# A change to a kernel

A Trainium2 kernel in raw Bass for eight cores. Each change is traced through the code before it is run; then its result is given, and at the end why.

## The inputs

The reference program's inputs, by name, type and shape, before any split over the cores:

~~~text
L0_attn_x: float32 [4, 4096, 1024]
L0_attn_ln1_w: float32 [1024]
L0_attn_ln1_b: float32 [1024]
L0_attn_qkv_w: float32 [3072, 1024]
L0_attn_qkv_b: float32 [3072]
L0_attn_proj_w: float32 [1024, 1024]
L0_attn_proj_b: float32 [1024]
L0_attn_ln2_w: float32 [1024]
L0_attn_ln2_b: float32 [1024]
L0_attn_fc1_w: float32 [4096, 1024]
L0_attn_fc1_b: float32 [4096]
L0_attn_fc2_w: float32 [1024, 4096]
L0_attn_fc2_b: float32 [1024]
L0_ffn_w1: float32 [8, 1024, 512]
L0_ffn_b1: float32 [8, 512]
L0_ffn_w2: float32 [8, 512, 1024]
L0_ffn_b2: float32 [8, 1024]
L0_ffn_centroids: float32 [8, 1024]
L0_ffn_w_route: float32 [8, 1024]
L0_c: float32 [4, 1024]
L0_wmod: float32 [1024, 6144]
~~~

## The kernel

This version passes the check below. Parts that the changes do not touch are left out, as marked.

~~~python
import numpy as np
import ml_dtypes
import concourse.bass as bass
import concourse.mybir as mybir
from concourse.bass_utils import run_bass_kernel_spmd
F32 = mybir.dt.float32
BF16 = mybir.dt.bfloat16
I32 = mybir.dt.int32
U32 = mybir.dt.uint32
AF = mybir.ActivationFunctionType
ALU = mybir.AluOpType
AX = mybir.AxisListType
ts = bass.ts
D = 1024
NT = 16
HEADS = 16
WIN = 384
DFF = 4096
NEXP = 8
DEXP = 512
EPS = 1e-5
QSCALE = 0.125
PARTS = (11, 5)
SLOTS = (29, 17)
NSTEP = NT * 8
def plan():
# ... lines 27 to 31 left out
    for t in range(NT):
        g, r = divmod(t, 4)
        G = g + 1
# ... lines 35 to 95 left out
ON_ACT = ("K", "Q", "V", "Z", "HV")
PLAN = plan()
UNITS = [u for s in range(-1, NSTEP + 1) for u in PLAN[s]]
assert len(set(UNITS)) == len(UNITS)
INDEX = {u: i for i, u in enumerate(UNITS)}
NTH = {}
# ... lines 102 to 124 left out
ROOT = roots()
STEP = {}
# ... lines 127 to 129 left out
def order():
    lead = SLOTS[0] - SLOTS[1]
    out = [(0, s) for s in range(lead)]
    for s in range(SLOTS[1]):
        out += [(1, s), (0, lead + s)]
    return out
def part_of(t):
    return 0 if t < PARTS[0] else 1
def place(t):
    return t + 1 if t < PARTS[0] else t - PARTS[0] + 1
ITEMS = order()
class Chain:
    def __init__(self, e, sem):
        self.e, self.sem, self.n = e, sem, 0
    def sig(self, inst):
        inst.then_inc(self.sem, 1)
        self.n += 1
    def wait(self):
        self.e.wait_ge(self.sem, self.n)
def slots_of(t):
    return [x % 8 for x in range(max(t - 1, 0), t + 2)]
def runs_of(t):
    out = []
    for j, s in enumerate(slots_of(t)):
        if out and s == out[-1][1] + out[-1][2]:
            out[-1][2] += 1
        else:
            out.append([j, s, 1])
    return out
def build_program():
    nc = bass.Bass("TRN2", target_bir_lowering=False, detect_race_conditions=False)
    def din(name, shape, dtype=F32):
        return nc.dram_tensor(name, list(shape), dtype, kind="ExternalInput").ap()
    x_in = din("x_in", [(NT + 1) * 128, D])
# ... lines 164 to 183 left out
    def scr(name, shape, dtype=F32):
        return nc.dram_tensor(name, list(shape), dtype, kind="Internal").ap()
    s_h = scr("s_h", [NT, 128, D])
    s_x1 = scr("s_x1", [NT, 128, D])
# ... lines 188 to 191 left out
    s_w1 = scr("s_w1", [NEXP, 128, 8 * DEXP], BF16)
    s_w2 = scr("s_w2", [NEXP, 128, 4 * D], BF16)
    s_mod = scr("s_mod", [1, 4 * D])
    y_out = [nc.dram_tensor(f"y{q}", [(PARTS[q] + 1) * 128, D], F32, kind="ExternalOutput").ap()
             for q in range(2)]
    sem = nc.alloc_semaphore
    def sems(*names):
        return [sem(n) for n in names]
    base = (nc.sbuf_base + 31) & ~31
    top = {"at": base}
    def put(name, shape, dtype, at=None):
        size = int(np.prod(shape[1:])) * (2 if dtype == BF16 else 4)
        if at is None:
            at = (top["at"] + 31) & ~31
            top["at"] = at + size
        assert at % 32 == 0 and at + size <= nc.sbuf_top, (name, at, size)
        return nc.alloc_sbuf_tensor_at(name, list(shape), dtype, offset=at).ap()
    def room(size):
        at = (top["at"] + 31) & ~31
        top["at"] = at + size
        assert top["at"] <= nc.sbuf_top, top
        return at
    KB = 1024
# ... lines 215 to 231 left out
    bst, mv, rs = ({k: [stat[:, 16 * (2 * j + i) + c0:16 * (2 * j + i) + c1] for i in range(2)]
                    for j, k in enumerate("xhys")} for c0, c1 in ((0, 12), (12, 14), (14, 16)))
# ... lines 234 to 256 left out
    F1 = room(64 * KB)
    ms_at, wk_at, wv_at, wq_at = F1, F1 + 16 * KB, F1 + 32 * KB, F1 + 48 * KB
    G1 = room(40 * KB)
    R2 = room(64 * KB)
# ... lines 261 to 299 left out
    banks = [nc.alloc_psum_tensor(f"bank{i}", [128, 512], F32) for i in range(8)]
    def bf(i):
        return banks[i].ap()
    def bb(i):
        return banks[i].bitcast(BF16).ap()
    def c3(ap, n):
        return ap.rearrange("p (c w) -> p c w", c=n)
    dve_ch, act_ch = sems("dve_ch", "act_ch")
# ... lines 308 to 326 left out
    def wait_unit(e, u):
        e.wait_ge(fevA if u[0] in ON_ACT else fevD, NTH[u])
    def wait_bank(e, i):
        if i >= 2:
            wait_unit(e, UNITS[i - 2])
    def sp_att(e):
        e.dma_start(smalls, smalls_in).then_inc(ldsm, 16)
        e.dma_start(ident_bf, ident_bf_in).then_inc(ld0, 16)
        for t in range(3):
            e.dma_start(xh[t], x_in[ts(t, 128), :]).then_inc(ldx[t], 16)
        e.dma_start(ident32, ident32_in).then_inc(ld0, 16)
        e.dma_start(cent, cent_in).then_inc(ld0, 16)
# ... lines 339 to 349 left out
        def prep(tau):
            if tau < NT:
                e.wait_ge(hrdy, tau + 1)
                e.dma_start(s_h[tau, :, :], xh[tau % 3]).then_inc(sth[tau % 3], 16)
            if tau + 3 <= NT:
                e.wait_ge(nrd, tau + 1)
                e.wait_ge(sth[tau % 3], 16 * (tau // 3 + 1))
                e.dma_start(xh[tau % 3], x_in[ts(tau + 3, 128), :]).then_inc(ldx[tau % 3], 16)
        def h_again(t):
            e.wait_ge(sth[t % 3], 16 * (t // 3 + 1))
            if t >= 2:
                e.wait_ge(stx1[t % 2], 16 * (t // 2))
                e.wait_ge(n2rd, t - 1)
            e.dma_start(hre[t % 2], s_h[t, :, :]).then_inc(ldh[t % 2], 16)
# ... lines 364 to 367 left out
        for t in range(NT + 1):
            if t >= 1:
                wait_unit(e, ("P", t - 1, 1))
                e.dma_start(s_x1[t - 1, :, :], hre[(t - 1) % 2]).then_inc(stx1[(t - 1) % 2], 16)
            if 2 <= t <= 9:
                wait_unit(e, ("M", t - 2, 0))
# ... lines 374 to 390 left out
        def cols(w, width, c0, n):
            return bass.AP(w.tensor, c0, [[width, 128], [128 * width, 8], [1, n]])
# ... lines 393 to 400 left out
        def mod_piece(n):
            if n >= 2:
                e.wait_ge(fmm, INDEX[("M", n - 2, 0)] + 1)
            e.dma_start(mst[n % 2], cols(wmod, 6 * D, 2 * D + n * 512, 512)).then_inc(ldmp[n % 2], 16)
        def fc1_block(b):
            e.dma_start(fc1w[:, b], cols(wfc1T, DFF, b * 512, 512)).then_inc(ldf1s[b], 16)
# ... lines 407 to 438 left out
    def pe_unit(e, u):
        kind, a, b = u
        i = INDEX[u]
        F = 6 + i % 2
# ... lines 443 to 523 left out
    def wait_pT(e, s):
        e.wait_ge(pteD if s % 2 == 0 else pteA, s // 2 + 1)
    def pe_ptrans(e, s):
        t = s // 8
        e.wait_ge(exd, 2 * s + 2)
        if s >= 1:
            wait_pT(e, s - 1)
        for x in range(2):
            for j in range(len(slots_of(t))):
                tr = e.transpose(bb(3)[:, ts(3 * x + j, 128)], Pb[s % 2][:, x, ts(j, 128)], ident_bf)
        tr.then_inc(ptm, 1)
# ... lines 535 to 576 left out
    def dve_unit(e, ch, u):
        kind, a, b = u
        i = INDEX[u]
        F = 6 + i % 2
# ... lines 581 to 609 left out
    def dve_stats(e, ch, k, t, X):
        e.bn_stats(bst[k][t % 2][:, 0:6], X[:, 0:512])
        ch.sig(e.bn_stats(bst[k][t % 2][:, 6:12], X[:, 512:1024]))
    def dve_aggr(e, ch, k, t):
        ch.wait()
        e.bn_aggr(mv[k][t % 2], bst[k][t % 2]).then_inc(rqs, 1)
        e.wait_ge(rqs, ROOT[k, t])
    def dve_shift(e, k, t):
        r = rs[k][t % 2]
        e.wait_ge(rqd, ROOT[k, t])
        return e.scalar_tensor_tensor(r[:, 1:2], mv[k][t % 2][:, 0:1], -1.0, r[:, 0:1],
                                      ALU.mult, ALU.mult)
    def pool_root(e, k, t):
        v = rs[k][t % 2][:, 1:2]
        e.wait_ge(rqs, ROOT[k, t])
        e.tensor_scalar(v, mv[k][t % 2][:, 1:2], EPS, None, ALU.add).then_inc(veps, 1)
        e.wait_ge(veps, STEP[k, t])
        e.tensor_tensor(rs[k][t % 2][:, 0:1], v, halves[:, 0:1], ALU.pow).then_inc(rqd, 1)
    def dve_prep(e, ch, tau, piece):
        X = xh[tau % 3]
# ... lines 630 to 650 left out
    def dve_ln2(e, ch, t, piece):
        if piece == 0:
            e.wait_ge(fevD, NTH[("P", t, 1)])
            dve_stats(e, ch, "y", t, hre[t % 2])
        elif piece == 1:
            if t >= 2:
                e.wait_ge(n2rd, t - 1)
            dve_aggr(e, ch, "y", t)
        else:
            dve_shift(e, "y", t).then_inc(n2st, 1)
    def dve_max(e, s):
        w = 128 * len(slots_of(s // 8))
        for x in range(2):
            i = 2 * s + x
            e.wait_ge(scm, i + 1)
            if i >= 8:
                e.wait_ge(exd, i - 7)
            e.tensor_reduce(nm[:, i % 8:i % 8 + 1], bf(i % 3)[:, 0:w], AX.X, ALU.min
                            ).then_inc(mxs, 1)
    def pT_views(s):
        w = 128 * len(slots_of(s // 8))
        return c3(pT[s % 2], 2)[:, :, 0:w], c3(bb(3)[:, 0:768], 2)[:, :, 0:w]
    def dve_ptcopy(e, s):
        e.wait_ge(ptm, s + 1)
        if s >= 2:
            e.wait_ge(avm, s - 1)
        dst, src = pT_views(s)
        e.tensor_copy(dst, src).then_inc(pteD, 1)
    def dve_norm(e, ch, q):
        t, r = divmod(q, 4)
        e.wait_ge(avm, 2 * q + 2)
        av = bf(4 + q % 2)[:, 0:260].rearrange("p (h w) -> p h w", h=4)
        ch.sig(e.reciprocal(rc.rearrange("p (h w) -> p h w", h=4), av[:, :, 64:65]))
        ch.wait()
        if t >= 2:
            e.wait_ge(fmm, INDEX[("A", t - 2, 0)] + 1)
        rb = bass.AP(rc.tensor, rc.offset, [[rc.ap[0][0], 128], [1, 4], [0, 64]])
        e.tensor_tensor(c3(ao[t % 2][:, ts(r, 256)], 4), av[:, :, 0:64], rb, ALU.mult
                        ).then_inc(nrm, 1)
    def dve_att(e, ch):
# ... lines 691 to 697 left out
        e.wait_ge(crepr, 1)
        cb = bass.AP(c_bf.tensor, c_bf.offset, [[c_bf.ap[0][0], 128], [1, 8], [0, 128]])
        e.tensor_copy(crep, cb).then_inc(crepr, 1)
        e.tensor_scalar(qb8, qkvb[:, 0:8], -QSCALE, None, ALU.mult)
        e.wait_ge(ld0, LD0)
        e.tensor_copy(c3(rt_bf, 8)[:, :, 8:16], c3(wr_st, 8))
        e.tensor_copy(fc2b_bf, fc2b32[32:33, :])
        e.tensor_copy(vb_bf, qkvb[:, 16:24]).then_inc(smr, 1)
# ... lines 706 to 709 left out
        for x in range(2):
            op = e.tensor_scalar(rep_c[:, ts(x, 512)], bf(2 + x), 1.0, None, ALU.add)
        op.then_inc(modr, 1)
        e.wait_ge(modr, 1)
# ... lines 714 to 728 left out
        for s in range(NSTEP):
            t, p = divmod(s, 8)
            if s + 1 < NSTEP:
                dve_max(e, s + 1)
            if s >= 1 and (s - 1) % 2 == 0:
                dve_ptcopy(e, s - 1)
            for u in PLAN[s]:
                if u[0] not in ON_ACT:
                    dve_unit(e, ch, u)
            if p < 6 and t + 8 <= NT:
                dve_prep(e, ch, t + 8, p)
            if t >= 1 and p >= 5:
                dve_ln2(e, ch, t - 1, p - 5)
            if p % 2 == 0 and s >= 2:
                dve_norm(e, ch, s // 2 - 1)
        dve_norm(e, ch, NSTEP // 2 - 1)
    def dve_cent(e, ch):
        e.wait_ge(cenr, 1)
        e.engine_nop().then_inc(rqs, 1)
        e.wait_ge(rqd, ROOT["c", 0])
        ch.sig(e.reciprocal(css[:, 1:2], css[:, 1:2]))
        ch.wait()
        e.tensor_scalar(cnorm_bf, cent, css[:, 1:2], None, ALU.mult).then_inc(cenr, 1)
    def act_unit(e, u):
        kind, a, b = u
        i = INDEX[u]
        F = 6 + i % 2
# ... lines 756 to 761 left out
        elif kind == "V" or kind == "HV":
            t, n = (a, b) if kind == "V" else (NT, a)
            dst = vS[:, t % 8, :].rearrange("p (h w) -> p h w", h=HEADS)[:, 8 * n:8 * n + 8, 0:64]
            op = e.activation(dst, c3(bf(F), 8), AF.Copy)
        else:
            for c in range(2):
# ... lines 768 to 773 left out
    def act_n(e, tau):
        e.wait_ge(nst, tau + 1)
        if 4 <= tau < NT:
            e.wait_ge(fmm, INDEX[("T", tau // 4 - 1, 3)] + 1)
        r = rs["h"][tau % 2]
        e.activation(nn[tau % 4] if tau < NT else nnh, xh[tau % 3], AF.Identity,
                     scale=r[:, 0:1], bias=r[:, 1:2]).then_inc(nrd, 1)
    def act_n2(e, t):
        e.wait_ge(n2st, t + 1)
        if t >= 4:
            e.wait_ge(fmm, INDEX[("Z", t // 4 - 1, 3)] + 1)
        r = rs["y"][t % 2]
        e.activation(n2[t % 4], hre[t % 2], AF.Identity, scale=r[:, 0:1], bias=r[:, 1:2]
                     ).then_inc(n2rd, 1)
    def act_softmax(e, s):
        w = 128 * len(slots_of(s // 8))
        if s >= 2:
            e.wait_ge(ptm, s - 1)
        for x in range(2):
            i = 2 * s + x
            e.wait_ge(mxs, i + 1)
            e.activation(Pb[s % 2][:, x, 0:w], bf(i % 3)[:, 0:w], AF.Exp,
                         bias=nm[:, i % 8:i % 8 + 1], scale=-1.0).then_inc(exd, 1)
    def act_ptcopy(e, s):
        e.wait_ge(ptm, s + 1)
        if s >= 2:
            e.wait_ge(avm, s - 1)
        dst, src = pT_views(s)
        e.activation(dst, src, AF.Copy).then_inc(pteA, 1)
    def act_att(e):
        e.wait_ge(ldsm, 16)
# ... lines 805 to 809 left out
        units = [u for u in PLAN[-1] if u[0] in ON_ACT]
        for n, u in enumerate(units):
            act_unit(e, u)
            if n % 5 == 4 and n // 5 < 4:
                act_n(e, 4 + n // 5)
        act_softmax(e, 0)
        for s in range(NSTEP):
            t, p = divmod(s, 8)
            if s >= 1 and (s - 1) % 2 == 1:
                act_ptcopy(e, s - 1)
            if s + 1 < NSTEP:
                act_softmax(e, s + 1)
            for u in PLAN[s]:
                if u[0] in ON_ACT:
                    act_unit(e, u)
            if p == 6 and t + 8 <= NT:
                act_n(e, t + 8)
            if p == 0 and t >= 2:
                act_n2(e, t - 2)
        act_ptcopy(e, NSTEP - 1)
    gT = put("gT", [128, 32, 512], BF16, G1)
    rep_gb = put("rep_gb", [128, D], F32, G1 + 32 * KB)
    gtmp = put("gtmp", [128, D], F32, G1 + 36 * KB)
    fc2w = put("fc2w", [128, 32, D], BF16, R2)
    xr = put("xr", [128, D], F32, R3)
    rep_g = put("rep_g", [128, D], F32, R3 + 4 * KB)
    rep_sb = put("rep_sb", [128, D], F32, R3 + 8 * KB)
    rep_cb = put("rep_cb", [128, D], F32, R3 + 12 * KB)
    h2bf = [put(f"h2bf{i}", [128, D], BF16, R3 + (16 + 2 * i) * KB) for i in range(2)]
    h2T = put("h2T", [128, D], BF16, R3 + 20 * KB)
    x1r = [put(f"x1r{i}", [128, D], F32, R3 + (22 + 4 * i) * KB) for i in range(2)]
    w1_bf = put("w1_bf", [128, NEXP, 8 * DEXP], BF16, F1)
    w2_bf = put("w2_bf", [128, NEXP, 4 * D], BF16, R2)
    yv = [put(f"yv{i}", [128, D], F32, (G1 + 4 * i * KB) if i < 4 else (R3 + (4 * i - 12) * KB))
          for i in range(6)]
    b2_bf = put("b2_bf", [NEXP, D], BF16, G1 + 16 * KB)
    xT = [put("xT0", [128, D], BF16, R3 + 30 * KB), put("xT1", [128, D], BF16, G1 + 18 * KB)]
    trash = put("trash", [128, D], BF16, G1 + 20 * KB)
    hx = [put(f"hx{i}", [128, D], BF16, G1 + k * KB) for i, k in enumerate((36, 38, 22, 24))]
    gX = [put(f"gX{i}", [128, DEXP], BF16, G1 + (26 + i) * KB) for i in range(2)]
    gXT = [put(f"gXT{i}", [128, DEXP], BF16, G1 + (28 + i) * KB) for i in range(2)]
    big = [put(f"big{q}", [128, SLOTS[q] * 8], F32, at) for q, at in
           enumerate((R3 + 30 * KB, G1 + 30 * KB))]
    lrow = [put(f"lrow{q}", [SLOTS[q], 256], F32, at + KB) for q, at in
            enumerate((R3 + 30 * KB, G1 + 30 * KB))]
    RB = 7
    ldf2s = [sem(f"ldf2_{i}") for i in range(8)]
    ldw1 = [sem(f"ldw1_{i}") for i in range(NEXP)]
    ldw2 = [sem(f"ldw2_{i}") for i in range(NEXP)]
    ldrg, ldrs, ldxr, ldgb, ldb1, ldb2 = sems("ldrg", "ldrs", "ldxr", "ldgb", "ldb1", "ldb2")
    ldx1 = sems("ldx1_0", "ldx1_1")
    f1m, gel, f2m, f2e, gready, s2r, h2r, h2sq, h2tr, h2ev, lgm, lge = sems(
        "f1m", "gel", "f2m", "f2e", "gready", "s2r", "h2r", "h2sq", "h2tr", "h2ev", "lgm", "lge")
    mrd, posm, posr, recr, cntm, tblr, eidr, ltm, lstr, ldl, gbr = sems(
        "mrd", "posm", "posr", "recr", "cntm", "tblr", "eidr", "ltm", "lstr", "ldl", "gbr")
    scs = sems("scs0", "scs1")
    sts2 = sems("sts2_0", "sts2_1")
    sth2 = sems("sth2_0", "sth2_1")
    ldhx = [sem(f"ldhx{i}") for i in range(4)]
    adds = [sem(f"adds{i}") for i in range(6)]
    xtr, xte, selr, e1m, gee, gtr, gte, e2m, yev = sems(
        "xtr", "xte", "selr", "e1m", "gee", "gtr", "gte", "e2m", "yev")
    def sp_mlp(e):
        e.wait_ge(stm, 16 * 8)
        e.wait_ge(stx1[1], 16 * 8)
        e.wait_ge(n2rd, NT)
        e.dma_start(rep_g, bass.AP(s_mod.tensor, 0, [[0, 128], [1, D]])).then_inc(ldrg, 16)
        e.wait_ge(stz, 16 * 4)
        e.dma_start(rep_sb, bass.AP(s_mod.tensor, D, [[0, 128], [1, D]])).then_inc(ldrs, 16)
        e.dma_start(rep_cb, bass.AP(s_mod.tensor, 2 * D, [[0, 128], [1, D]])).then_inc(ldrs, 16)
        e.wait_ge(stx1[0], 16 * 8)
        def store_y(t):
            e.wait_ge(s2r, t + 1)
            e.dma_start(y_out[part_of(t)][ts(place(t), 128), :], x1r[t % 2]).then_inc(sts2[t % 2], 16)
        def store_h2(t):
            e.wait_ge(h2r, t + 1)
            e.dma_start(s_h2[part_of(t)][ts(place(t), 128), :], h2bf[t % 2]).then_inc(sth2[t % 2], 16)
        for t in range(NT):
            g, lt = divmod(t, 4)
            if t == 1:
                e.wait_ge(gready, 1)
            if t >= 2:
                store_y(t - 2)
                e.wait_ge(sts2[t % 2], 16 * (t // 2))
            e.dma_start(x1r[t % 2], s_x1[t, :, :]).then_inc(ldx1[t % 2], 16)
            if t >= 1:
                store_h2(t - 1)
            e.dma_start(xr, x_in[ts(t, 128), :]).then_inc(ldxr, 16)
            if lt == 0:
                e.wait_ge(f1m, 32 * (g + 1))
                if g < 3:
                    e.dma_start(zT.rearrange("p c w -> p (c w)"), s_zT[g + 1]).then_inc(ldz, 16)
                else:
                    e.dma_start(rep_gb, bass.AP(s_mod.tensor, 3 * D, [[0, 128], [1, D]])
                                ).then_inc(ldgb, 16)
        store_y(NT - 2)
        e.wait_ge(ldb1, 32)
        e.wait_ge(f2m, 2 * NT)
        e.dma_start(b2_bf, s_b2).then_inc(ldb2, 16)
        store_y(NT - 1)
        store_h2(NT - 1)
    def pool_scatter(e, t):
        e.wait_ge(recr, t + 1)
        if t == 0:
            e.wait_ge(ldum, 96)
        for c in range(2):
            e.indirect_dma_start(s_list[part_of(t)],
                                 bass.IndirectOffsetOnAxis(idx2[t % 2][:, c:c + 1], 0),
                                 rec[t % 2][:, 2 * c:2 * c + 2], None).then_inc(scs[t % 2], 16)
    def pool_power(e, k, t):
        e.wait_ge(rqs, ROOT[k, t])
        if k == "r":
            e.tensor_tensor(rinv, ssq, halves[:, 0:1], ALU.pow).then_inc(rqd, 1)
        else:
            e.tensor_tensor(e2, e_const, dif, ALU.pow).then_inc(rqd, 1)
    def pool_blocks(e, q):
        last = PARTS[0] if q == 0 else NT
        e.wait_ge(tblr, q + 1)
        e.wait_ge(scs[0], 32 * ((last + 1) // 2))
        e.wait_ge(scs[1], 32 * (last // 2))
        n = SLOTS[q]
        e.indirect_dma_start(lrow[q], None, s_list[q].rearrange("(b w) c -> b (w c)", w=128),
                             bass.IndirectOffsetOnAxis(blk[0:n, :], 0)).then_inc(ldl, 16)
    def pool_mlp(e):
        e.dma_start(s_b2, b2_in).then_inc(ldb1, 16)
        e.wait_ge(avm, NSTEP)
        for b in range(8):
            if b == 6:
                e.wait_ge(fmm, INDEX[("P", 15, 1)] + 1)
            src = bass.AP(wfc2T.tensor, b * 4 * 128 * D, [[D, 128], [128 * D, 4], [1, D]])
            e.dma_start(fc2w[:, 4 * b:4 * b + 4], src).then_inc(ldf2s[b], 16)
        e.dma_start(b1_bf, b1_in).then_inc(ldb1, 16)
        pool_root(e, "y", 15)
        for t in range(NT):
            lt = t % 4
            if lt >= 2:
                pool_scatter(e, t - 2)
            if t == 14:
                pool_rows(e, 0)
                pool_rows(e, 1)
            pool_root(e, "s", t)
            if t < 8:
                src = bass.AP(w1_in.tensor, t * D * DEXP, [[DEXP, 128], [128 * DEXP, 8], [1, DEXP]])
                e.dma_start(s_w1[t].rearrange("p (k n) -> p k n", k=8), src).then_inc(ldf1s[t], 16)
                src = bass.AP(w2_in.tensor, t * D * DEXP, [[D, 128], [128 * D, 4], [1, D]])
                e.dma_start(s_w2[t].rearrange("p (k n) -> p k n", k=4), src).then_inc(ldf2s[t], 16)
            if lt >= 1:
                pool_power(e, "r", t - 1)
                pool_power(e, "g", t - 1)
            if lt == 3 and t < NT - 1:
                pool_scatter(e, t - 1)
                pool_power(e, "r", t)
                pool_power(e, "g", t)
                pool_scatter(e, t)
            if t == 11:
                pool_blocks(e, 0)
    def pe_r(e, t, bank):
        e.wait_ge(h2r, t + 1)
        if t >= 1:
            e.wait_ge(h2ev, t)
        for c in range(8):
            tr = e.transpose(bb(bank)[:, ts(c, 128)], h2bf[t % 2][:, ts(c, 128)], ident_bf)
        tr.then_inc(h2tr, 1)
    def pe_l(e, t):
        e.wait_ge(h2ev, t + 1)
        if t >= 1:
            e.wait_ge(lge, t)
        else:
            wait_unit(e, ("Z", 3, 2))
            wait_unit(e, ("Z", 3, 3))
        for k in range(8):
            mm = e.matmul(bf(RB)[:, 0:16], h2T[:, ts(k, 128)], rt_bf[:, ts(k, 16)],
                          start=(k == 0), stop=(k == 7))
        mm.then_inc(lgm, 1)
    def pe_x(e, t):
        e.wait_ge(mrd, t + 1)
        if t >= 1:
            e.wait_ge(posr, t)
        e.matmul(bf(RB)[:, 16:24], tri, m_bf, start=True, stop=False)
        e.matmul(bf(RB)[:, 16:24], ones_all, macc[part_of(t)], start=False, stop=True
                 ).then_inc(posm, 1)
    def pe_n(e, q):
        e.wait_ge(recr, PARTS[0] if q == 0 else NT)
        e.wait_ge(posr, 12 if q == 0 else NT)
        e.matmul(bf(RB)[:, 24:32], ones_all, macc[q], start=True, stop=True).then_inc(cntm, 1)
    def pe_lists(e, q):
        n = SLOTS[q]
        e.wait_ge(ldl, 16 * (q + 1))
        l3 = lrow[q].rearrange("s (w c) -> s c w", c=2)
        e.transpose(bf(RB)[:, 64:64 + n], l3[:, 0, :], ident32[0:n, 0:n])
        e.transpose(bf(RB)[:, 128:128 + n], l3[:, 1, :], ident32[0:n, 0:n]).then_inc(ltm, 1)
    def pe_mlp(e):
        late = PLAN[NSTEP]
        for g in range(4):
            e.wait_ge(ldz, 16 * (g + 1))
            for m in range(32):
                mu = 32 * g + m
                if g == 0:
# ... lines 1008 to 1010 left out
                    elif m == 4:
                        pe_unit(e, late[1])
                        pe_unit(e, late[2])
                    elif m >= 16 and m < 20:
                        pe_unit(e, late[3 + m - 16])
                else:
                    if m == 2:
                        pe_x(e, 4 * g - 2)
                    elif m == 4:
                        pe_r(e, 4 * g - 1, 3)
                    elif m == 8:
                        pe_l(e, 4 * g - 1)
                    elif m == 16:
                        pe_x(e, 4 * g - 1)
                    elif g == 3 and m == 20:
                        pe_n(e, 0)
                    elif g == 3 and m == 31:
                        pe_lists(e, 0)
                if mu < 3:
# ... lines 1030 to 1036 left out
            for lt in range(4):
                t = 4 * g + lt
                for n in range(2):
                    if t >= 1:
                        e.wait_ge(f2e, 2 * t + n - 1)
                    else:
                        e.wait_ge(nrm, 64)
                    e.matmul(bf(4 + n), ones_all[32:33, :], fc2b_bf[:, ts(n, 512)],
                             start=True, stop=False)
                    for m in range(32):
                        if lt == 0 and n == 0:
                            e.wait_ge(gel, 32 * g + m + 1)
                            if g == 0:
                                e.wait_ge(ldf2s[m // 4], 16)
                        mm = e.matmul(bf(4 + n), gT[:, m, ts(lt, 128)], fc2w[:, m, ts(n, 512)],
                                      start=False, stop=(m == 31))
                    mm.then_inc(f2m, 1)
                    if n == 0:
                        if lt >= 2:
                            pe_x(e, t - 2)
                        if lt >= 1:
                            pe_r(e, t - 1, 3)
                        if t == NT - 1:
                            pe_rows(e, 0)
                    elif lt >= 1:
                        pe_l(e, t - 1)
    def act_sq(e, t):
        e.wait_ge(h2r, t + 1)
        for n in range(2):
            i = 2 * t + n
            if i >= 1:
                e.wait_ge(h2sq, i)
            e.activation(bf(6) if t < NT - 1 else trash[:, ts(n, 512)], h2bf[t % 2][:, ts(n, 512)],
                         AF.Square, accum_out=r2_all[:, i:i + 1]).then_inc(h2sq, 1)
    def act_mlp(e):
        late = PLAN[NSTEP]
        act_n2(e, 14)
        for g in range(4):
            for m in range(32):
                mu = 32 * g + m
                if g == 0:
                    if m == 10:
                        act_n2(e, 15)
                    elif m >= 16 and m < 20:
                        act_unit(e, late[3 + m - 16])
                e.wait_ge(f1m, mu + 1)
                e.activation(gT[:, m, :], bf(mu % 3), AF.Gelu, bias=fc1b[:, m:m + 1]).then_inc(gel, 1)
                if g >= 1 and m == 6:
                    act_sq(e, 4 * g - 1)
            if g == 3:
                for x in range(NEXP):
                    e.wait_ge(ldf1s[x], 32)
                    e.dma_start(w1_bf[:, x, :], s_w1[x]).then_inc(ldw1[x], 16)
            for t in range(4 * g, 4 * g + 3):
                act_sq(e, t)
        act_rows(e, 0)
        e.wait_ge(f2m, 2 * NT)
        for x in range(NEXP):
            e.wait_ge(ldf2s[x], 32)
            e.dma_start(w2_bf[:, x, :], s_w2[x]).then_inc(ldw2[x], 16)
    def dve_mlp(e, ch):
        late = PLAN[NSTEP]
        for u in late[0:3]:
            dve_unit(e, ch, u)
        dve_ln2(e, ch, 15, 0)
        dve_ln2(e, ch, 15, 1)
        dve_ln2(e, ch, 15, 2)
        e.wait_ge(ldrs, 32)
        e.tensor_scalar(rep_cb, rep_cb, 1.0, None, ALU.add)
        e.wait_ge(fmm, INDEX[("P", 15, 1)] + 1)
        dve_gate_row(e, ch, rep_g, x1r[1], ldrg).then_inc(gready, 1)
        for t in range(NT):
            lt = t % 4
            if t == NT - 1:
                for i in range(4):
                    dve_sel(e, i)
            for n in range(2):
                e.wait_ge(f2m, 2 * t + n + 1)
                if n == 0:
                    e.wait_ge(ldx1[t % 2], 16 * (t // 2 + 1))
                y = x1r[t % 2][:, ts(n, 512)]
                e.tensor_add(y, bf(4 + n), y).then_inc(f2e, 1)
                if n == 0:
                    if lt >= 2:
                        dve_route2(e, ch, t - 2)
                    if lt >= 1:
                        dve_h2T(e, t - 1, 3)
            s2 = x1r[t % 2]
            e.wait_ge(f2e, 2 * t + 2)
            ch.sig(e.tensor_mul(s2, s2, rep_g))
            e.wait_ge(ldxr, 16 * (t + 1))
            ch.wait()
            e.tensor_add(s2, s2, xr).then_inc(s2r, 1)
            e.wait_ge(s2r, t + 1)
            dve_stats(e, ch, "s", t, s2)
            dve_aggr(e, ch, "s", t)
            ch.sig(e.scalar_tensor_tensor(xr, s2, mv["s"][t % 2][:, 0:1], rep_cb,
                                          ALU.subtract, ALU.mult))
            ch.wait()
            e.wait_ge(rqd, ROOT["s", t])
            if t >= 2:
                e.wait_ge(h2tr, t - 1)
                e.wait_ge(h2sq, 2 * t - 2)
                e.wait_ge(sth2[t % 2], 16 * (t // 2))
            e.scalar_tensor_tensor(h2bf[t % 2], xr, rs["s"][t % 2][:, 0:1], rep_sb,
                                   ALU.mult, ALU.add).then_inc(h2r, 1)
            if lt >= 1:
                dve_route1(e, ch, t - 1)
            if lt == 3 and t < NT - 1:
                dve_route2(e, ch, t - 1)
                dve_h2T(e, t, 3)
                dve_route1(e, ch, t)
                dve_route2(e, ch, t)
            if t == 11:
                dve_table(e, ch, 0)
                dve_lists(e, 0)
            if t == 13:
                dve_gate_row(e, ch, rep_gb, gtmp, ldgb).then_inc(gbr, 1)
    def dve_h2T(e, t, bank):
        e.wait_ge(h2tr, t + 1)
        if t >= 1:
            e.wait_ge(lgm, t)
        e.tensor_copy(h2T, bb(bank)).then_inc(h2ev, 1)
    def dve_route1(e, ch, t):
        e.wait_ge(h2sq, 2 * t + 2)
        e.tensor_scalar(ssq, r2_all[:, 2 * t:2 * t + 1], r2_all[:, 2 * t + 1:2 * t + 2], 1e-24,
                        ALU.add, ALU.max).then_inc(rqs, 1)
        e.wait_ge(lgm, t + 1)
        e.wait_ge(rqd, ROOT["r", t])
        e.tensor_scalar(lg, bf(RB)[:, 0:8], rinv, None, ALU.mult).then_inc(dve_ch, 1)
        ch.n += 1
        ch.wait()
        e.tensor_add(lg, lg, bf(RB)[:, 8:16]).then_inc(lge, 1)
        e.wait_ge(lge, t + 1)
        for c in range(2):
            top, places = (mx, ix8) if c == 0 else (mx2, ix82)
            chosen = m12[:, 8 * c:8 * c + 8]
            ch.sig(e.max(top, lg))
            ch.wait()
            ch.sig(e.max_index(places, top, lg))
            if c == 1:
                if t >= 1:
                    e.wait_ge(rqd, ROOT["g", t - 1])
                e.tensor_tensor(dif, mx2[:, 0:1], mx[:, 0:1], ALU.subtract).then_inc(rqs, 1)
            ch.wait()
            ch.sig(e.tensor_copy(ixf[:, c:c + 1], places[:, 0:1]))
            ch.wait()
            ch.sig(e.tensor_scalar(chosen, iota8, ixf[:, c:c + 1], None, ALU.is_equal))
            ch.wait()
            if c == 0:
                ch.sig(e.scalar_tensor_tensor(lg, chosen, -1e30, lg, ALU.mult, ALU.add))
                ch.wait()
        e.tensor_add(m_bf, m12[:, 0:8], m12[:, 8:16]).then_inc(mrd, 1)
    def rep(a, dims):
        return bass.AP(a.tensor, a.offset, [[a.ap[0][0], a.ap[0][1]]] + dims)
    def dve_route2(e, ch, t):
        q = part_of(t)
        r = rec[t % 2]
        e.wait_ge(posm, t + 1)
        e.tensor_add(posb, bf(RB)[:, 16:24], ebase[q]).then_inc(posr, 1)
        e.wait_ge(posr, t + 1)
        ch.sig(e.tensor_tensor(c3(prod, 2), c3(m12, 2), rep(posb, [[0, 2], [1, 8]]), ALU.mult))
        ch.wait()
        ch.sig(e.reduce_sum(rep(ixf, [[1, 2], [1, 1]]), c3(prod, 2), axis=AX.X))
        ch.wait()
        if t >= 2:
            e.wait_ge(scs[t % 2], 32 * (t // 2))
        e.tensor_copy(idx2[t % 2], ixf)
        e.wait_ge(rqd, ROOT["g", t])
        ch.sig(e.tensor_scalar(gsum, e2, 1.0, None, ALU.add))
        ch.wait()
        ch.sig(e.reciprocal(r[:, 1:2], gsum))
        ch.wait()
        e.tensor_tensor(r[:, 3:4], r[:, 1:2], e2, ALU.mult)
        e.tensor_scalar(rep(r, [[2, 2]]), rep(pidx, [[0, 2]]), 128.0 * place(t), None, ALU.add)
        e.tensor_add(macc[q], macc[q], m_bf).then_inc(recr, 1)
    def dve_table(e, ch, q):
        P, S = PARTS[q], SLOTS[q]
        def step(op):
            ch.sig(op)
            ch.wait()
        e.wait_ge(cntm, q + 1)
        step(e.tensor_copy(cnt, bf(RB)[:, 24:32]))
        step(e.tensor_tensor(c3(big[q][:, 0:8 * P], 8), rep(cnt, [[1, 8], [0, P]]),
                             rep(thr, [[0, 8], [1, P]]), ALU.is_gt))
        step(e.reduce_sum(rep(tls, [[1, 8], [1, 1]]), c3(big[q][:, 0:8 * P], 8), axis=AX.X))
        step(e.tensor_scalar(tls, tls, 1.0, None, ALU.max))
        step(e.tensor_tensor(c3(big[q][:, 0:64], 8), c3(cmask, 8), rep(tls, [[0, 8], [1, 8]]), ALU.mult))
        step(e.reduce_sum(rep(cum, [[1, 8], [1, 1]]), c3(big[q][:, 0:64], 8), axis=AX.X))
        e.tensor_scalar(wgt, tls, -1.0, float(P), ALU.mult, ALU.add)
        step(e.tensor_scalar(gep, cum, pidx, None, ALU.is_le))
        step(e.tensor_mul(gep, gep, wgt))
        step(e.reduce_sum(blkf, gep, axis=AX.X))
        step(e.tensor_add(blkf, blkf, pidx))
        e.tensor_copy(blk, blkf).then_inc(tblr, 1)
        step(e.tensor_tensor(big[q][:, 0:8 * S].rearrange("p (s x) -> p s x", x=8),
                             rep(siota, [[1, S], [0, 8]]), rep(cum, [[0, S], [1, 8]]), ALU.is_ge))
        step(e.reduce_sum(rep(eid_row, [[1, S], [1, 1]]),
                          big[q][:, 0:8 * S].rearrange("p (s x) -> p s x", x=8), axis=AX.X))
        step(e.tensor_scalar(eid_row, eid_row, 7.0, None, ALU.min))
        e.tensor_copy(eid[q], eid_row[:, 0:S])
        e.tensor_scalar(selc[q], eid_row[:, 0:S], pidx, None, ALU.is_equal).then_inc(eidr, 1)
    def dve_lists(e, q):
        S = SLOTS[q]
        e.wait_ge(ltm, q + 1)
        e.tensor_copy(tok[q], bf(RB)[:, 64:64 + S])
        e.tensor_copy(gat[q], bf(RB)[:, 128:128 + S]).then_inc(lstr, 1)
    def dve_gate_row(e, ch, g, tmp, ld):
        e.wait_ge(ld, 16)
        ch.sig(e.scalar_tensor_tensor(tmp, g, -1.0, g, ALU.mult, ALU.max))
        ch.wait()
        ch.sig(e.tensor_scalar(tmp, tmp, 0.25, None, ALU.max))
        ch.wait()
        ch.sig(e.tensor_scalar(g, g, 0.0, 2.0, ALU.is_ge, ALU.mult))
        ch.wait()
        return e.scalar_tensor_tensor(g, g, -1.0, tmp, ALU.add, ALU.mult)
    NI = len(ITEMS)
    ON_ACT_X = 12
    def pool_rows(e, i):
        q, s = ITEMS[i]
        e.wait_ge(lstr, q + 1)
        if i == 0:
            e.wait_ge(gbr, 1)
        if s == 0:
            last = PARTS[0] if q == 0 else NT
            e.wait_ge(sth2[0], 16 * ((last + 1) // 2))
            e.wait_ge(sth2[1], 16 * (last // 2))
        if i >= 4:
            e.wait_ge(xtr, i - 3)
        elif i >= 2:
            e.wait_ge(f2m, 2 * NT)
        e.indirect_dma_start(hx[i % 4], None, s_h2[q], bass.IndirectOffsetOnAxis(tok[q][:, s:s + 1], 0)
                             ).then_inc(ldhx[i % 4], 16)
    def pool_add(e, i):
        q, s = ITEMS[i]
        before = [j for j in range(i) if ITEMS[j][0] == q]
# ... lines 1273 to 1276 left out
        else:
            last = PARTS[0] if q == 0 else NT
            e.wait_ge(sts2[0], 16 * ((last + 1) // 2))
            e.wait_ge(sts2[1], 16 * (last // 2))
        e.indirect_dma_start(y_out[q], bass.IndirectOffsetOnAxis(tok[q][:, s:s + 1], 0), yv[i % 6],
                             None, compute_op=ALU.add).then_inc(adds[i % 6], 16)
    def pool_exp(e):
        for i in range(2, 4):
            pool_rows(e, i)
        for i in range(NI):
            if i == 2:
                pool_scatter(e, NT - 2)
                pool_power(e, "r", NT - 1)
                pool_power(e, "g", NT - 1)
            if i == 3:
                pool_scatter(e, NT - 1)
            if i == 5:
                pool_blocks(e, 1)
            if i + 4 < NI:
                pool_rows(e, i + 4)
            pool_add(e, i)
    def pe_rows(e, i):
        e.wait_ge(ldhx[i % 4], 16 * (i // 4 + 1))
        if i >= 1:
            e.wait_ge(xte, i)
        for c in range(8):
            tr = e.transpose(bb(0)[:, ts(c, 128)], hx[i % 4][:, ts(c, 128)], ident_bf)
        tr.then_inc(xtr, 1)
    def pe_weights(e, w, v, c):
        return w[:, bass.ds(v, 1), c:c + 512].rearrange("p x n -> p (x n)")
    def pe_forget(e, v):
        for c in range(0, 4096, 512):
            o = pe_weights(e, w1_bf, v, c).offset
            e.free_register(e.lower_val(o * 2))
            e.free_register(e.lower_val(o))
        e.free_register(v.val)
    def pe_expert(e, q, s):
        r = e.alloc_register(f"expert{q}_{s}")
        e.reg_load(r, eid[q][0:1, s:s + 1])
        return e.snap(r, donate=True, min_val=0, max_val=NEXP - 1)
    def pe_first(e, i, v):
        if i < NEXP:
            e.wait_ge(ldw1[i], 16)
        if i >= 1:
            e.wait_ge(gee, i)
        if i == 0:
            e.wait_ge(ldb1, 32)
        e.wait_ge(selr, i + 1)
        e.wait_ge(xte, i + 1)
        e.matmul(bf(1), sel[i % 4], b1_bf, start=True, stop=False)
        for k in range(8):
            w = pe_weights(e, w1_bf, v, 512 * k)
            mm = e.matmul(bf(1), xT[i % 2][:, ts(k, 128)], w, start=False, stop=(k == 7))
            e.free_register(e.lower_val(w.offset * 2 + F1))
        mm.then_inc(e1m, 1)
    def pe_turn(e, i):
        e.wait_ge(gee, i + 1)
        if i >= 1:
            e.wait_ge(gte, i)
        for c in range(4):
            tr = e.transpose(bb(2)[:, ts(c, 128)], gX[i % 2][:, ts(c, 128)], ident_bf)
        tr.then_inc(gtr, 1)
    def y_banks(i):
        return (4, 5) if i % 2 == 0 else (3, 6)
    def pe_second(e, i, v):
        if i < NEXP:
            e.wait_ge(ldw2[i], 16)
        e.wait_ge(gte, i + 1)
        if i == 0:
            e.wait_ge(ldb2, 16)
            e.wait_ge(f2e, 2 * NT)
        elif i == 1:
            e.wait_ge(h2ev, NT - 1)
            e.wait_ge(h2sq, 2 * NT - 2)
        else:
            e.wait_ge(yev, i - 1)
        for n, b in enumerate(y_banks(i)):
            e.matmul(bf(b), sel[i % 4], b2_bf[:, ts(n, 512)], start=True, stop=False)
            for k in range(4):
                w = pe_weights(e, w2_bf, v, 1024 * k + 512 * n)
                mm = e.matmul(bf(b), gXT[i % 2][:, ts(k, 128)], w, start=False, stop=(k == 3))
                e.free_register(e.lower_val(w.offset * 2 + R2))
        mm.then_inc(e2m, 1)
        pe_forget(e, v)
    def pe_late(e, i):
        if i == 2:
            pe_x(e, NT - 2)
            e.wait_ge(xte, i + 1)
            pe_r(e, NT - 1, 0)
        elif i == 3:
            pe_l(e, NT - 1)
        elif i == 4:
            pe_x(e, NT - 1)
        elif i == 5:
            pe_n(e, 1)
        elif i == 8:
            pe_lists(e, 1)
    def pe_exp(e):
        was = None
        for i in range(NI):
            q, s = ITEMS[i]
            pe_late(e, i)
# ... lines 1379 to 1384 left out
            if i == 2:
                e.wait_ge(h2ev, NT)
            if i + 1 < NI:
                pe_rows(e, i + 1)
            if i >= 1:
                pe_second(e, i - 1, was)
            was = v
        pe_turn(e, NI - 1)
        pe_second(e, NI - 1, was)
    def act_rows(e, i):
        e.wait_ge(xtr, i + 1)
        if i >= 2:
            e.wait_ge(e1m, i - 1)
        e.activation(xT[i % 2], bb(0), AF.Copy).then_inc(xte, 1)
    def act_gelu(e, i):
        e.wait_ge(e1m, i + 1)
        if i >= 2:
            e.wait_ge(gtr, i - 1)
        e.activation(gX[i % 2], bf(1), AF.Gelu).then_inc(gee, 1)
    def act_turn(e, i):
        e.wait_ge(gtr, i + 1)
        if i >= 2:
            e.wait_ge(e2m, i - 1)
        e.activation(gXT[i % 2], bb(2)[:, 0:512], AF.Copy).then_inc(gte, 1)
    def act_exp(e):
        for i in range(NI):
            if i >= 1:
                act_turn(e, i - 1)
            act_gelu(e, i)
            if i == 1:
                act_sq(e, NT - 1)
            if i + 1 < ON_ACT_X:
                act_rows(e, i + 1)
        act_turn(e, NI - 1)
    def dve_sel(e, i):
        q, s = ITEMS[i]
        if s == 0 and q == 1:
            e.wait_ge(eidr, 2)
        if i >= 4:
            e.wait_ge(e2m, i - 3)
        e.tensor_scalar(sel[i % 4], ones_all[0:8, :], selc[q][0:8, s:s + 1], None, ALU.mult
                        ).then_inc(selr, 1)
    def dve_rows(e, i):
        e.wait_ge(xtr, i + 1)
        e.wait_ge(e1m, i - 1)
        e.tensor_copy(xT[i % 2], bb(0)).then_inc(xte, 1)
    def dve_y(e, i):
        q, s = ITEMS[i]
        e.wait_ge(e2m, i + 1)
        if i >= 6:
            e.wait_ge(adds[i % 6], 16 * (i // 6))
        for n, b in enumerate(y_banks(i)):
            op = e.scalar_tensor_tensor(yv[i % 6][:, ts(n, 512)], bf(b), gat[q][:, s:s + 1],
                                        rep_gb[:, ts(n, 512)], ALU.mult, ALU.mult)
        op.then_inc(yev, 1)
    def dve_exp(e, ch):
        for i in range(NI):
            if i == 2:
                dve_route2(e, ch, NT - 2)
                dve_h2T(e, NT - 1, 0)
            elif i == 3:
                dve_route1(e, ch, NT - 1)
            elif i == 4:
                dve_route2(e, ch, NT - 1)
            elif i == 5:
                dve_table(e, ch, 1)
            elif i == 8:
                dve_lists(e, 1)
            if i >= 4:
                dve_sel(e, i)
            if i + 1 >= ON_ACT_X and i + 1 < NI:
                dve_rows(e, i + 1)
            if i >= 1:
                dve_y(e, i - 1)
        dve_y(e, NI - 1)
    with nc.Block() as block:
        @block.sync
        def _(e):
            sp_att(e)
            sp_mlp(e)
        @block.tensor
        def _(e):
            pe_att(e)
            pe_mlp(e)
            pe_exp(e)
        @block.vector
        def _(e):
            ch = Chain(e, dve_ch)
            dve_att(e, ch)
            dve_mlp(e, ch)
            dve_exp(e, ch)
        @block.scalar
        def _(e):
            act_att(e)
            act_mlp(e)
            act_exp(e)
        @block.gpsimd
        def _(e):
            pool_att(e)
            pool_mlp(e)
            pool_exp(e)
            for b in range(6):
                e.wait_ge(adds[b], 16 * len(range(b, NI, 6)))
    return nc
def _stage_inputs(inputs):
    f32 = np.float32
    def arr(name):
        return np.asarray(inputs["L0_" + name], f32)
    def fm(v):
        return v.reshape(-1, 128).T
    x = arr("attn_x")
    c = arr("c")
# ... lines 1497 to 1526 left out
    for core in range(8):
# ... lines 1528 to 1530 left out
        m = dict(shared)
        m["x_in"] = np.ascontiguousarray(tiles[order].reshape(17 * 128, D))
        m["smalls_in"] = np.ascontiguousarray(np.concatenate([fm(c[b])] + smalls + [const], axis=1))
        in_maps.append(m)
    return in_maps
_prog_cache = {}
def _get_program():
    key = "program"
    if key not in _prog_cache:
        _prog_cache[key] = build_program()
    return _prog_cache[key]
def kernel(**inputs):
    in_maps = _stage_inputs(inputs)
# ... lines 1544 to 1546 left out
    for core in range(8):
# ... lines 1548 to 1552 left out
        else:
            out[b, 16:32] = y[::-1]
    return out.reshape(4, 4096, D)
~~~

## The check

Each version is built for the chip and then run in the instruction-level simulator with its race detector on. The run must end, and the outputs must be finite and agree with the reference within bounds. A version can fail by a data race, a semaphore race, a deadlock, NaN or inf, wrong values, a read of memory that it has not written, or a refusal by the build. The simulator fills memory that was never written with NaN and refuses most reads of bytes that still belong to an earlier tile. The race detector takes semaphore waits and drains, with what follows from them, as order. Queue order serves between TensorE's matmuls and transposes, except in the row-tile case below; on another engine it does not order a compute instruction's write after an earlier compute instruction's read, whatever the distance. It also counts as data races, when nothing orders them, two engines on one PSUM bank and 32-partition quadrant, reads included; two matmuls from different row tiles of one tiling mode into one bank and quadrant; and two Pool instructions in which different Q7 cores both read or both write the same 16 partitions, the cores being counted from each operand's start partition. A wait on an engine's compute instruction covers its earlier compute instructions. Most reads of SBUF or PSUM bytes last written under another tensor's name are refused, padding included.

## Change 1, to the kernel above

~~~diff
--- before.py
+++ after.py
@@ -838,8 +838,8 @@
     h2bf = [put(f"h2bf{i}", [128, D], BF16, R3 + (16 + 2 * i) * KB) for i in range(2)]
     h2T = put("h2T", [128, D], BF16, R3 + 20 * KB)
     x1r = [put(f"x1r{i}", [128, D], F32, R3 + (22 + 4 * i) * KB) for i in range(2)]
-    w1_bf = put("w1_bf", [128, NEXP, 8 * DEXP], BF16, F1)
-    w2_bf = put("w2_bf", [128, NEXP, 4 * D], BF16, R2)
+    w1_bf = put("w1_bf", [128, 8, NEXP * DEXP], BF16, F1)
+    w2_bf = put("w2_bf", [128, 8, NEXP * 512], BF16, R2)
     yv = [put(f"yv{i}", [128, D], F32, (G1 + 4 * i * KB) if i < 4 else (R3 + (4 * i - 12) * KB))
           for i in range(6)]
     b2_bf = put("b2_bf", [NEXP, D], BF16, G1 + 16 * KB)
@@ -884,17 +884,24 @@
         def store_h2(t):
             e.wait_ge(h2r, t + 1)
             e.dma_start(s_h2[part_of(t)][ts(place(t), 128), :], h2bf[t % 2]).then_inc(sth2[t % 2], 16)
+        def load_x1(t):
+            e.dma_start(x1r[t % 2], s_x1[t, :, :]).then_inc(ldx1[t % 2], 16)
+        def load_x(t):
+            e.dma_start(xr, x_in[ts(t, 128), :]).then_inc(ldxr, 16)
+        load_x1(0)
+        load_x(0)
+        e.wait_ge(gready, 1)
+        load_x1(1)
         for t in range(NT):
             g, lt = divmod(t, 4)
-            if t == 1:
-                e.wait_ge(gready, 1)
-            if t >= 2:
-                store_y(t - 2)
-                e.wait_ge(sts2[t % 2], 16 * (t // 2))
-            e.dma_start(x1r[t % 2], s_x1[t, :, :]).then_inc(ldx1[t % 2], 16)
             if t >= 1:
+                e.wait_ge(s2r, t)
+                load_x(t)
+                store_y(t - 1)
                 store_h2(t - 1)
-            e.dma_start(xr, x_in[ts(t, 128), :]).then_inc(ldxr, 16)
+                if t + 1 < NT:
+                    e.wait_ge(sts2[(t - 1) % 2], 16 * ((t - 1) // 2 + 1))
+                    load_x1(t + 1)
             if lt == 0:
                 e.wait_ge(f1m, 32 * (g + 1))
                 if g < 3:
@@ -902,7 +909,6 @@
                 else:
                     e.dma_start(rep_gb, bass.AP(s_mod.tensor, 3 * D, [[0, 128], [1, D]])
                                 ).then_inc(ldgb, 16)
-        store_y(NT - 2)
         e.wait_ge(ldb1, 32)
         e.wait_ge(f2m, 2 * NT)
         e.dma_start(b2_bf, s_b2).then_inc(ldb2, 16)
@@ -942,8 +948,6 @@
         pool_root(e, "y", 15)
         for t in range(NT):
             lt = t % 4
-            if lt >= 2:
-                pool_scatter(e, t - 2)
             if t == 14:
                 pool_rows(e, 0)
                 pool_rows(e, 1)
@@ -953,6 +957,8 @@
                 e.dma_start(s_w1[t].rearrange("p (k n) -> p k n", k=8), src).then_inc(ldf1s[t], 16)
                 src = bass.AP(w2_in.tensor, t * D * DEXP, [[D, 128], [128 * D, 4], [1, D]])
                 e.dma_start(s_w2[t].rearrange("p (k n) -> p k n", k=4), src).then_inc(ldf2s[t], 16)
+            if lt >= 2:
+                pool_scatter(e, t - 2)
             if lt >= 1:
                 pool_power(e, "r", t - 1)
                 pool_power(e, "g", t - 1)
@@ -1052,14 +1058,14 @@
                                       start=False, stop=(m == 31))
                     mm.then_inc(f2m, 1)
                     if n == 0:
-                        if lt >= 2:
-                            pe_x(e, t - 2)
                         if lt >= 1:
                             pe_r(e, t - 1, 3)
                         if t == NT - 1:
                             pe_rows(e, 0)
                     elif lt >= 1:
                         pe_l(e, t - 1)
+                        if lt >= 2:
+                            pe_x(e, t - 2)
     def act_sq(e, t):
         e.wait_ge(h2r, t + 1)
         for n in range(2):
@@ -1086,14 +1092,14 @@
             if g == 3:
                 for x in range(NEXP):
                     e.wait_ge(ldf1s[x], 32)
-                    e.dma_start(w1_bf[:, x, :], s_w1[x]).then_inc(ldw1[x], 16)
+                    e.dma_start(w1_bf[:, :, ts(x, 512)], c3(s_w1[x], 8)).then_inc(ldw1[x], 16)
             for t in range(4 * g, 4 * g + 3):
                 act_sq(e, t)
         act_rows(e, 0)
         e.wait_ge(f2m, 2 * NT)
         for x in range(NEXP):
             e.wait_ge(ldf2s[x], 32)
-            e.dma_start(w2_bf[:, x, :], s_w2[x]).then_inc(ldw2[x], 16)
+            e.dma_start(w2_bf[:, :, ts(x, 512)], c3(s_w2[x], 8)).then_inc(ldw2[x], 16)
     def dve_mlp(e, ch):
         late = PLAN[NSTEP]
         for u in late[0:3]:
@@ -1116,11 +1122,8 @@
                     e.wait_ge(ldx1[t % 2], 16 * (t // 2 + 1))
                 y = x1r[t % 2][:, ts(n, 512)]
                 e.tensor_add(y, bf(4 + n), y).then_inc(f2e, 1)
-                if n == 0:
-                    if lt >= 2:
-                        dve_route2(e, ch, t - 2)
-                    if lt >= 1:
-                        dve_h2T(e, t - 1, 3)
+                if n == 0 and lt >= 1:
+                    dve_h2T(e, t - 1, 3)
             s2 = x1r[t % 2]
             e.wait_ge(f2e, 2 * t + 2)
             ch.sig(e.tensor_mul(s2, s2, rep_g))
@@ -1130,16 +1133,24 @@
             e.wait_ge(s2r, t + 1)
             dve_stats(e, ch, "s", t, s2)
             dve_aggr(e, ch, "s", t)
-            ch.sig(e.scalar_tensor_tensor(xr, s2, mv["s"][t % 2][:, 0:1], rep_cb,
-                                          ALU.subtract, ALU.mult))
+            if t >= 1:
+                e.wait_ge(h2sq, 2 * t)
+            for n, b in enumerate((3, 6)):
+                op = e.scalar_tensor_tensor(bf(b), s2[:, ts(n, 512)], mv["s"][t % 2][:, 0:1],
+                                            rep_cb[:, ts(n, 512)], ALU.subtract, ALU.mult)
+            ch.sig(op)
             ch.wait()
             e.wait_ge(rqd, ROOT["s", t])
             if t >= 2:
                 e.wait_ge(h2tr, t - 1)
                 e.wait_ge(h2sq, 2 * t - 2)
                 e.wait_ge(sth2[t % 2], 16 * (t // 2))
-            e.scalar_tensor_tensor(h2bf[t % 2], xr, rs["s"][t % 2][:, 0:1], rep_sb,
-                                   ALU.mult, ALU.add).then_inc(h2r, 1)
+            for n, b in enumerate((3, 6)):
+                op = e.scalar_tensor_tensor(h2bf[t % 2][:, ts(n, 512)], bf(b), rs["s"][t % 2][:, 0:1],
+                                            rep_sb[:, ts(n, 512)], ALU.mult, ALU.add)
+            op.then_inc(h2r, 1)
+            if lt >= 2:
+                dve_route2(e, ch, t - 2)
             if lt >= 1:
                 dve_route1(e, ch, t - 1)
             if lt == 3 and t < NT - 1:
@@ -1302,13 +1313,14 @@
         for c in range(8):
             tr = e.transpose(bb(0)[:, ts(c, 128)], hx[i % 4][:, ts(c, 128)], ident_bf)
         tr.then_inc(xtr, 1)
-    def pe_weights(e, w, v, c):
-        return w[:, bass.ds(v, 1), c:c + 512].rearrange("p x n -> p (x n)")
+    w1_parts = [put(f"w1_part{k}", [128, NEXP, 512], BF16, F1 + 8 * KB * k) for k in range(8)]
+    w2_parts = [put(f"w2_part{k}", [128, NEXP, 512], BF16, R2 + 8 * KB * k) for k in range(8)]
+    def pe_weights(e, part, v):
+        return part[:, bass.ds(v, 1), :].rearrange("p x n -> p (x n)")
     def pe_forget(e, v):
-        for c in range(0, 4096, 512):
-            o = pe_weights(e, w1_bf, v, c).offset
-            e.free_register(e.lower_val(o * 2))
-            e.free_register(e.lower_val(o))
+        o = pe_weights(e, w1_parts[0], v).offset
+        e.free_register(e.lower_val(o * 2))
+        e.free_register(e.lower_val(o))
         e.free_register(v.val)
     def pe_expert(e, q, s):
         r = e.alloc_register(f"expert{q}_{s}")
@@ -1325,9 +1337,9 @@
         e.wait_ge(xte, i + 1)
         e.matmul(bf(1), sel[i % 4], b1_bf, start=True, stop=False)
         for k in range(8):
-            w = pe_weights(e, w1_bf, v, 512 * k)
+            w = pe_weights(e, w1_parts[k], v)
             mm = e.matmul(bf(1), xT[i % 2][:, ts(k, 128)], w, start=False, stop=(k == 7))
-            e.free_register(e.lower_val(w.offset * 2 + F1))
+            e.free_register(e.lower_val(w.offset * 2 + F1 + 8 * KB * k))
         mm.then_inc(e1m, 1)
     def pe_turn(e, i):
         e.wait_ge(gee, i + 1)
@@ -1353,9 +1365,9 @@
         for n, b in enumerate(y_banks(i)):
             e.matmul(bf(b), sel[i % 4], b2_bf[:, ts(n, 512)], start=True, stop=False)
             for k in range(4):
-                w = pe_weights(e, w2_bf, v, 1024 * k + 512 * n)
+                w = pe_weights(e, w2_parts[2 * k + n], v)
                 mm = e.matmul(bf(b), gXT[i % 2][:, ts(k, 128)], w, start=False, stop=(k == 3))
-                e.free_register(e.lower_val(w.offset * 2 + R2))
+                e.free_register(e.lower_val(w.offset * 2 + R2 + 8 * KB * (2 * k + n)))
         mm.then_inc(e2m, 1)
         pe_forget(e, v)
     def pe_late(e, i):
@@ -1450,8 +1462,8 @@
                 dve_table(e, ch, 1)
             elif i == 8:
                 dve_lists(e, 1)
-            if i >= 4:
-                dve_sel(e, i)
+            if i >= 3 and i + 1 < NI:
+                dve_sel(e, i + 1)
             if i + 1 >= ON_ACT_X and i + 1 < NI:
                 dve_rows(e, i + 1)
             if i >= 1:
~~~

### Trace

1. Hunks in order.
- `w1_bf` and `w2_bf` reshaped to [128, 8, 4096] BF16, still 64 KiB per partition at F1 and R2.
- SP: `load_x1`, `load_x`, new prefetch order; touches `x1r`, `xr`, `s2r`, `sts2`, `gready`.
- Pool: `pool_scatter(t - 2)` goes behind `pool_root("s", t)` and the weight DMAs.
- PE: `pe_x(t - 2)` goes behind `pe_l(t - 1)`.
- ACT: weight DMAs fill 512-column slices across eight blocks.
- DVE: the centred row goes to PSUM banks 3 and 6 instead of `xr`; `dve_route2(t - 2)` moves behind `h2r`.
- New tensors `w1_part0..7`, `w2_part0..7`; `pe_weights`, `pe_forget`, `pe_first`, `pe_second` use them.
- `dve_sel` runs one item earlier.

2. Layout of the weights. `w1_bf[:, :, ts(x, 512)]` is [128, 8, 512], as is `c3(s_w1[x], 8)`. Block k of a partition starts at F1 + 8 KiB·k, expert x at 1 KiB·x inside it. `w1_part{k}` is [128, 8, 512] BF16, 8 KiB, at F1 + 8 KiB·k, so `part[:, v, :]` names the same bytes. For w2, `s_w2[x]` holds k·1024 + 512·n + column, so block 2k + n is right. The numbers match; names are a separate matter (step 9).

3. SP prefetch. Is `x1r[1]` overwritten while `dve_gate_row(..., x1r[1], ldrg)` uses it as scratch? `e.wait_ge(gready, 1)` precedes `load_x1(1)`, so no. At t=1, `wait s2r 1` precedes `load_x(1)`; the last reader of `xr` is now `tensor_add(s2, s2, xr).then_inc(s2r, 1)`. Then `store_y(0)`, `wait sts2[0] 16`, `load_x1(2)`. That store follows s2r, but DVE still reads `s2` for statistics and the centring at t=0. Does `load_x1(2)` overwrite it too early? Before it comes `store_h2(0)` with `e.wait_ge(h2r, 1)`, and h2r is incremented after all reads of `s2`. At t=8, h2r 8 likewise guards `load_x1(9)`; at t=15 nothing is loaded ahead, and `store_y(14)` is inside the loop, `store_y(15)` after it. Each of SP's waits on `sts2` is for the full count of the stores issued so far on that semaphore.

4. SP against the other queues. At t=4, s2r 4 and h2r 4 need DVE's t=3 up to its `h2r`, and that part needs only the first z group. Then f1m 64 releases the third z group. PE's group 1 uses the load issued at t=0. At t=12, f1m 128 precedes `rep_gb`, used by DVE at t=13. No cycle.

5. Bank 3. Previous contents are the `pe_r(t-1, 3)` transposes, read by `dve_h2T(t - 1, 3)`. Queue order does not cover DVE's write after its own read, but the n=1 `tensor_add` follows that copy and `e.wait_ge(f2e, 2 * t + 2)` covers it. For t=4 the copy ran in the lt==3 block of t=3, earlier still. PE writes the bank again only in `pe_r(t)`, behind `h2r` t+1. At t=0 the older users are ordered through f2m, since PE waited for gel 32 and nrm 64.

6. Bank 6. ACT's `act_sq(t - 1)` writes `bf(6)`; DVE waits h2sq 2t, e.g. 2 at t=1, 16 at t=8, 30 at t=15. For t=4, `act_sq(3)` sits at m == 6 of group 1. `act_sq(t)` waits h2r t+1, after DVE's reads. The late ACT units end by m=19, before the gel counts that PE waits for. In the experts, `pe_second(1)` writes banks 3 and 6 after `pe_late(2)`, whose `pe_r(15, 0)` waits h2r 16. Operands are fp32 writes to PSUM, and each instruction has one PSUM tensor input, which the Trainium skill's PSUM page permits.

7. Router order. At t=2, PE does `pe_l(1)` (h2ev 2, lge 1) then `pe_x(0)` (mrd 1). DVE reaches `dve_h2T(1)` before its n=1 add, later h2r 3, then `dve_route2(0)` on posm 1, then `dve_route1(1)`. Could PE write bank 7 during a DVE read? lge and mrd cover route1's reads; route2(t-3) precedes route1(t-2) and so is inside lge t-1. At t=15, `pe_x(13)` then route2(13), route1(14). Pool at t=2 does the "s" root before waiting recr 1; with the old order DVE's later route2 would have waited on that root, so the move is needed. rqs increments keep their order: s(t), r(t-1), g(t-1). The `roots` body is left out, but this sequence is unchanged.

8. `dve_sel`. At i=3, `dve_sel(4)` waits e2m 1, from `pe_second(0)` on PE's trip 1. At i=11, `dve_sel(12)` is ITEMS[12] = (1, 0), and eidr 2 came at i=5. At i=44, `dve_sel(45)` waits e2m 42, available without sel 45. It closes; the middle lines of `pe_exp` are left out.

9. New names: who writes `w1_part0` before its first read? `put` makes a fresh tensor through `nc.alloc_sbuf_tensor_at(name, ...)`. The last printed writes of those bytes before that read are `e.dma_start(w1_bf[:, :, ts(x, 512)], ...)`, under the name `w1_bf`. `pe_first(0, v)` waits ldw1[0] 16, then uses `pe_weights(e, w1_parts[0], v)` as the moving operand, which reads name `w1_part0`. The bytes and the ordering are right, but the owner recorded by the last write is `w1_bf`. The check says that most reads of bytes last written under another tensor's name are refused. No printed line writes any `w1_part`; `pe_second` repeats it with `w2_parts` against `w2_bf`. The register-held offset changes the address at run time, not the tensor named, so it does not excuse the read.

10. Do the register frees fail earlier? The offset expression is now v·512 for every part, freed once in `pe_forget`, with address expressions freed per matmul at F1 + 8 KiB·k. Nothing printed shows a double free; the builder's caching is not visible.

11. Weighing. Steps 3 to 8 close on their waits. Step 9 is met on every schedule at the first weight matmul of item 0. The forecast is a refused read of bytes still belonging to `w1_bf`; the remaining doubt is how strictly names are kept for register-indexed operands.

Verdict before the run: it reads memory that it has not written, or goes out of bounds (chance of passing: 10 in 100).

### Result

The version read memory that it had not written, or went out of bounds.

~~~text
RuntimeError: Attempt to read data for sbuf tensor w1_part0_163 (id: 126) accessed memory that's potentially conflicting with
  - w1_bf_139 (line 208, 
~~~

## Trying a fix

Step 9 found this: the message's reader is `w1_part0`, the owner of the bytes `w1_bf`; the text is cut after line 208. `w2_parts` against `w2_bf` has the same slip. A repair must write under the names read, which also keeps the shared v·512 offset.

~~~diff
--- before.py
+++ after.py
@@ -1093,5 +1093,6 @@
                 for x in range(NEXP):
                     e.wait_ge(ldf1s[x], 32)
-                    e.dma_start(w1_bf[:, :, ts(x, 512)], c3(s_w1[x], 8)).then_inc(ldw1[x], 16)
+                    for k in range(8):
+                        e.dma_start(w1_parts[k][:, x, :], s_w1[x][:, ts(k, 512)]).then_inc(ldw1[x], 16)
             for t in range(4 * g, 4 * g + 3):
                 act_sq(e, t)
@@ -1100,5 +1101,6 @@
         for x in range(NEXP):
             e.wait_ge(ldf2s[x], 32)
-            e.dma_start(w2_bf[:, :, ts(x, 512)], c3(s_w2[x], 8)).then_inc(ldw2[x], 16)
+            for k in range(8):
+                e.dma_start(w2_parts[k][:, x, :], s_w2[x][:, ts(k, 512)]).then_inc(ldw2[x], 16)
     def dve_mlp(e, ch):
         late = PLAN[NSTEP]
@@ -1329,5 +1331,5 @@
     def pe_first(e, i, v):
         if i < NEXP:
-            e.wait_ge(ldw1[i], 16)
+            e.wait_ge(ldw1[i], 16 * 8)
         if i >= 1:
             e.wait_ge(gee, i)
@@ -1353,5 +1355,5 @@
     def pe_second(e, i, v):
         if i < NEXP:
-            e.wait_ge(ldw2[i], 16)
+            e.wait_ge(ldw2[i], 16 * 8)
         e.wait_ge(gte, i + 1)
         if i == 0:
~~~

Eight transfers per expert fill the eight parts under their own names, in the same bytes and behind the same waits as before. Each adds 16, so 128 on `ldw1[x]` or `ldw2[x]` means that all have landed. The parts are defined before the block calls `act_mlp`, and no space is added. The new risk is the counts, which both waits now match; a race elsewhere in the change, hidden until now, remains possible. Chance of passing: 85 in 100.

The patched version passed the check.

The run confirms that writing each part under the name that is read clears the refusal, for `w1_parts` and `w2_parts`; neither hunk was tested alone, and the patched version was not run on a chip. It makes the names agree and keeps the parts and their shared offset; the same weights still go to the same bytes, so it quiets the check and repairs nothing that a chip would have computed wrongly. It gives up one transfer per expert and layer for eight. `w1_bf` and `w2_bf` stay declared, and no printed line uses them.

## Why change 1 failed

The rule comes from the stated check: most reads of bytes last written under another tensor's name are refused, the matmul's moving operand here included, however well the addresses and the waits agree. The kernel before the change met it because its weights were filled and read through `w1_bf` and `w2_bf` themselves.

On a chip the code gives no harm: block k, expert x lies at F1 + 8 KiB·k + 1 KiB·x under both names, and the matmul waited for ldw1. So only the checker objects, and the repair satisfies its naming rule without moving a byte.

The trace in hindsight. Step 9 decided it: it found that no printed line writes any `w1_part` and that ldw1 orders the bytes but does not change their owner. Three details elsewhere are false. In step 1, `w1_bf` and `w2_bf` were not reshaped: they were [128, 8, 4096] before, and only the meaning of the axes changed. In step 5, PE does not write bank 3 again only in `pe_r(t)`: `pe_r(15, 0)` uses bank 0, and after t=15 the next write of bank 3 is in `pe_second(1)`, which step 6 orders. In step 6, not each instruction has a PSUM input: the centring reads only SBUF and writes fp32 to PSUM, while the second pass reads one PSUM tensor and writes `h2bf` in SBUF; both keep the limit of one PSUM input. The recounted numbers hold: 8 KiB blocks with 1 KiB per expert, f1m 64 and 128, h2sq 2, 16 and 30, ITEMS[12] = (1, 0), and 46 items with `dve_sel(45)` waiting for e2m 42.

The result settles step 11's doubt: a register-indexed operand is checked under its tensor's name. Step 10's doubt about frees is settled by the failing run itself: it was built and reached a read in the simulator, so the build refused no free. Step 8 rested partly on left-out lines of `pe_exp`, and step 7 on `roots`. The patched version leaves the lines of steps 3 to 8 as they were and passes, so no second fault lay behind the refusal in this check.

To carry over. When a change adds a second tensor over bytes that another tensor fills, check that the last write of those bytes before each new read uses the name that the read uses; matching addresses and a correct wait do not satisfy this check.
